# A change to a kernel

A Trainium2 kernel in raw Bass. Each change is traced through the code before it is run; then its result is given, and at the end why.

## The inputs

From the reference program:

~~~python
kernel_name = 'mk_early_fusion_embed_d1_tok_img768_r4_630dcc'
~~~

The reference program's inputs, by name, type and shape:

~~~text
x: float32 [16, 3, 128, 128]
x_txt: int32 [16, 128]
L0_tok_ln_weight: float32 [3840]
L0_tok_ln_bias: float32 [3840]
L0_tok_proj_weight: float32 [192, 3840]
L0_tok_proj_bias: float32 [192]
L0_txt_wte: float32 [50257, 192]
L0_txt_W_proj: float32 [512, 192]
L0_txt_ln_w: float32 [192]
L0_txt_ln_b: float32 [192]
L0_txt_W_val: float32 [512, 192]
L0_txt_W_out: float32 [192, 512]
L0_txt_trace0: float32 [8, 64, 64]
L0_attn_qkv_w: float32 [576, 192]
L0_attn_proj_w: float32 [192, 192]
L0_attn_proj_b: float32 [192]
L0_attn_rand_matrix: float32 [12, 16, 32]
L0_ffn_weight_t: int8 [192, 192]
L0_ffn_bias: float32 [192]
~~~

## The kernel

This version passes the check below. Parts that the changes do not touch are left out, as marked.

~~~python
from contextlib import ExitStack
import concourse.bass as bass
from concourse import mybir
ALU = mybir.AluOpType
ACT = mybir.ActivationFunctionType
AX = mybir.AxisListType
F32 = mybir.dt.float32
BF16 = mybir.dt.bfloat16
I32 = mybir.dt.int32
I8 = mybir.dt.int8
B, CH, IMG = 16, 3, 128
PATCH = 16
NW = IMG // PATCH
WIN = PATCH + 2
ROWS = CH * WIN
PIX = ROWS * WIN
PCH = -(-PIX // 128)
PK = PATCH * PATCH * 5 * CH
SEQ = 128
SPB = 8
TT = SEQ // SPB
D = 192
DA, DB = 128, D - 128
NHT, DT = 8, 64
HT = NHT * DT
NH, DH, M = 12, 16, 32
G = 3
HG = NH // G
GD, GM = HG * DH, HG * M
GO = GD + HG
NP = NW * NW
KB = PK // 8
ZB = PATCH // 2 * CH * WIN
TOK = NP + SEQ
PAIRS = B // 2
PT = 2 * TOK
EPS = 1e-5
ATT_EPS = 1e-12
ACT_SCALE = 0.02
EFF_SCALE = 0.02 * 0.01
LR, DECAY = 0.1, 0.99
MAGIC = 1.5 * 2.0 ** 23
def early_fusion_embed(nc, x, x_txt, ln_weight, ln_bias, proj_weight, proj_bias, wte, W_proj, ln_w, ln_b,
                       W_val, W_out, trace0, qkv_w, att_proj_w, att_proj_b, rand_matrix, ffn_w, ffn_b, out):
    with ExitStack() as ctx:
        def sb(name, shape, dt=F32):
            return ctx.enter_context(nc.sbuf_tensor(name, shape, dt))
        def sem(name):
            return ctx.enter_context(nc.semaphore(name))
        bank = [ctx.enter_context(nc.psum_tensor(f"bank{i}", [128, 512], F32)) for i in range(8)]
        ident = sb("ident", [128, 128])
        identb = sb("identb", [128, 128], BF16)
        ones = sb("ones", [128, 128])
        half = sb("half", [128, 16])
        kdiag = sb("kdiag", [GD, HG, M])
        edge = sb("edge", [128, B])
        inner = sb("inner", [128, 1])
        wqk = sb("wqk", [128, G, D])
        wv_a, wv_b = sb("wv_a", [DA, D]), sb("wv_b", [DB, D])
        wo_a, wo_b = sb("wo_a", [DA, D]), sb("wo_b", [DB, D])
        wqkT_a, wqkT_b = sb("wqkT_a", [DA, G * 128]), sb("wqkT_b", [DB, G * 128])
        wvoT_a, wvoT_b = sb("wvoT_a", [DA, 2 * D]), sb("wvoT_b", [DB + 1, 2 * D])
        headmask = sb("headmask", [128, GD])
        bdq, bdk = sb("bdq", [128, G, GM]), sb("bdk", [128, G, GM])
        ffn8_a, ffn8_b = sb("ffn8_a", [DA, D // 4], I32), sb("ffn8_b", [DB, D // 4], I32)
        ffnw_a, ffnw_b = sb("ffnw_a", [DA, D], BF16), sb("ffnw_b", [DB, D], BF16)
        fbias = sb("fbias", [128, D])
        norm = sb("norm", [128, 2, PK // 128])
        norm3 = sb("norm3", [128, 3, 2, PK // 128], BF16)
        sel = sb("sel", [6, 3, 128], BF16)
        junk = sb("junk", [128, PIX])
# ... lines 72 to 75 left out
        H = rows[:, 0:PAIRS * 3 * D].rearrange("p (t d) -> p t d", d=D)
# ... lines 77 to 93 left out
        mult = sb("mult", [128, PIX])
# ... lines 95 to 104 left out
        at = [0]
        def cut(parts, cols):
            lo = at[0]
            at[0] += cols
            return arena[0:parts, lo:at[0]]
        pw_a, pw_b = cut(DA, PK), cut(128, PK // 2)
        xc = cut(128, 2 * PCH * 128).rearrange("p (w n) -> p w n", w=2)
        xsq = cut(128, PIX)
        nrow = arena[0:6, at[0]:at[0] + PK // 2].bitcast(BF16)
# ... lines 114 to 116 left out
        U = cut(128, 4 * D).rearrange("p (j d) -> p j d", j=4)
        assert 2 * PCH * 128 >= PK // 2
        HP = arena[:, 14400 - NW * D:14400].rearrange("p (w d) -> p w d", w=NW)
        assert at[0] <= 14400 - NW * D
        at[0] = 0
# ... lines 122 to 142 left out
        ld = {n: sem(f"ld_{n}") for n in loads}
        ldpwa = [sem(f"ld_pwa{k}") for k in range(4)]
        ldx = [sem(f"ld_x{h}") for h in range(NW)]
        ldtok = [sem(f"ld_tok{t}") for t in range(TT + 2)]
        idx_zeroed, xp_zeroed, tr0_zeroed, bd_zeroed = sem("idx_zeroed"), sem("xp_zeroed"), sem("tr0_zeroed"), sem("bd_zeroed")
        dve_done, pool_done = sem("dve_done"), sem("pool_done")
        ident_ready, kdiag_ready, half_ready = sem("ident_ready"), sem("kdiag_ready"), sem("half_ready")
        ones_ready, edge_ready = sem("ones_ready"), sem("edge_ready")
        bd_ready, ffnw_ready, wp_ready, wf_ready, dg_ready = (
            sem("bd_ready"), sem("ffnw_ready"), sem("wp_ready"), sem("wf_ready"), sem("dg_ready"))
        norm3_ready = sem("norm3_ready")
        sel_ready, bc_mm, bc_read = sem("sel_ready"), sem("bc_mm"), sem("bc_read")
# ... lines 155 to 184 left out
        SHIFT = [(0, 0), (0, -1), (0, 1), (-1, 0), (1, 0)]
        def window(t4, dy, dx, rows=PATCH):
            return t4[:, :, 1 + dy:1 + dy + rows, 1 + dx:1 + dx + PATCH]
        def rows_of(col, t):
            lo = (SEQ, 0, 2 * SEQ)[t]
            return col[:, lo:lo + 128]
# ... lines 191 to 205 left out
        EARLY = list(batches())
        NE = len(EARLY)
        LATE = [([(wf_a[:, (4 * k + j) * 128:(4 * k + j + 1) * 128], j * DA) for j in range(4)],
# ... lines 209 to 211 left out
        TEXT_AT = {3: (0, 1), 5: (2, 3), 7: (4, 5, 6, 7)}
        def steps(eng, step):
            step(0, (True, False, False))
            step(1, (True, True, False))
            with eng.Fori(2, PAIRS, 1) as s:
                step(s, (True, True, True))
            step(PAIRS, (False, True, True))
            step(PAIRS + 1, (False, False, True))
        def wait_apart(eng, semaphore, count):
            eng.wait_ge(semaphore, count)
            eng.sem_inc(passed, 1)
        def freed(s, on, what):
            if not on[2]:
                return s + 1
            before = 3 * s - 4 if on[1] else 3 * s - 5
            order = ["proj", "v", "ffn"] if on[0] else ["proj", "ffn"]
            return before + order.index(what) + 1
        def freed6(s, on, what):
            if not on[2]:
                return s + 1
            return (2 * s - 2 if on[1] else 2 * s - 3) + ("proj", "v").index(what) + 1
        block = ctx.enter_context(nc.Block())
        @block.sync
        def _(sp):
            sp.dma_start(idx[:, 0:TT], x_txt.rearrange("b (s t) -> (b s) t", t=TT)).then_inc(ld["idx"], 16)
            sp.wait_ge(idx_zeroed, 1)
            sp.dma_start(idx[0:127, TT:TT + 2],
                         x_txt.rearrange("b (s t) -> (b s) t", t=TT)[1:128, 0:2]).then_inc(ld["idx2"], 16)
            for k in range(4):
                sl = slice(k * PK // 4, (k + 1) * PK // 4)
                sp.dma_start(pw_a[:, sl], proj_weight[0:DA, sl]).then_inc(ldpwa[k], 16)
            for k in range(2):
                sp.dma_start(pw_b[64 * k:64 * k + 64, :],
                             proj_weight[DA:D, k * PK // 2:(k + 1) * PK // 2]).then_inc(ld["pwb"], 16)
            sp.wait_ge(xp_zeroed, 4)
            for h in range(NW):
                y0, y1 = max(PATCH * h - 1, 0), min(PATCH * (h + 1) + 1, IMG)
                r0 = y0 - (PATCH * h - 1)
                for c in range(CH):
                    sp.dma_start(xp4[h * B:(h + 1) * B, c, r0:r0 + y1 - y0, 1:1 + IMG],
                                 x[:, c, y0:y1, :]).then_inc(ldx[h], 16)
            for b in range(B):
                if b == 0:
                    sp.wait_ge(hp_ready, NW)
                lo = (b % 2) * NP
                sp.dma_start(H[lo:lo + NP, 3 * (b // 2), :],
                             HP[b::B, :, :]).then_inc(regrouped[b // 2], 16)
            def step(s, on):
                if on[2]:
                    p = s - 2
                    sp.wait_ge(rows_freed, freed(s, on, "ffn"))
                    sp.dma_start(out[bass.ds(2 * p, 2), 0:NP, :],
                                 H[:, bass.ds(3 * p, 1), :].rearrange("p t d -> p (t d)")).then_inc(stored, 16)
                    sp.dma_start(out[bass.ds(2 * p, 2), NP:TOK, :].rearrange("b n d -> n b d"),
                                 H[:, bass.ds(3 * p + 1, 2), :]).then_inc(stored, 16)
            steps(sp, step)
            sp.wait_ge(stored, 32 * PAIRS)
        @block.scalar
        def _(act):
            act.dma_start(norm[:, 0, :], ln_weight.rearrange("(p k) -> p k", p=128)).then_inc(ld["norm"], 16)
            act.dma_start(norm[:, 1, :], ln_bias.rearrange("(p k) -> p k", p=128)).then_inc(ld["norm"], 16)
            act.dma_start(lnwt[:, :], ln_w.rearrange("(a k) -> a k", a=1).broadcast_to([128, D])).then_inc(ld["lnt"], 16)
            act.dma_start(lnbt[:, :], ln_b.rearrange("(a k) -> a k", a=1).broadcast_to([128, D])).then_inc(ld["lnt"], 16)
            act.dma_start(wp[:, :, 0:D], W_proj.rearrange("(j p) d -> p j d", p=128)).then_inc(ld["wp"], 16)
            act.wait_ge(norm3_ready, 3)
            for a in range(2):
                for q in range(3):
                    act.dma_start(nrow[3 * a + q:3 * a + q + 1, :],
                                  norm3[64 * a:64 * a + 64, q, :, :].rearrange("p v k -> p (v k)")).then_inc(ld["nrow"], 16)
            act.dma_start(wval[:, :, :], W_val.rearrange("(j p) d -> p j d", p=128)).then_inc(ld["wval"], 16)
            act.dma_start(wout_a[:, :], W_out[0:DA, :]).then_inc(ld["wout"], 16)
            act.dma_start(wout_b[:, :], W_out[DA:D, :]).then_inc(ld["wout"], 16)
            act.wait_ge(tr0_zeroed, 1)
            for e in range(2):
                act.dma_start(tr0[e * DT:(e + 1) * DT, :, e * DT:(e + 1) * DT],
                              trace0.rearrange("(j e) p q -> e p j q", e=2)[e]).then_inc(ld["tr0"], 16)
            for k in range(2):
                act.dma_start(wqk[k * GD:(k + 1) * GD, :, :],
                              qkv_w[k * D:(k + 1) * D, :].rearrange("(g p) d -> p g d", p=GD)).then_inc(ld["wqk"], 16)
            act.dma_start(wv_a[:, :], qkv_w[2 * D:2 * D + DA, :]).then_inc(ld["wv"], 16)
            act.dma_start(wv_b[:, :], qkv_w[2 * D + DA:3 * D, :]).then_inc(ld["wv"], 16)
            act.dma_start(wo_a[:, :], att_proj_w[0:DA, :]).then_inc(ld["wo"], 16)
            act.dma_start(wo_b[:, :], att_proj_w[DA:D, :]).then_inc(ld["wo"], 16)
            act.dma_start(pb_a[:, :], proj_bias[0:DA].rearrange("(k a) -> k a", a=1)).then_inc(ld["pb"], 16)
            act.dma_start(pb_b[:, :], proj_bias[DA:D].rearrange("(k a) -> k a", a=1)).then_inc(ld["pb"], 16)
            act.wait_ge(bd_zeroed, 2)
            for t, lo in ((bdq, 0), (bdk, GD)):
                for h in range(HG):
                    act.dma_start(t[lo + h * DH:lo + (h + 1) * DH, :, h * M:(h + 1) * M],
                                  rand_matrix.rearrange("(g h) d m -> h d g m", h=HG)[h]).then_inc(ld["rand"], 16)
            act.dma_start(ffn8_a[:, :], ffn_w[0:DA, :]).then_inc(ld["ffnw"], 16)
            act.dma_start(ffn8_b[:, :], ffn_w[DA:D, :]).then_inc(ld["ffnw"], 16)
            act.dma_start(fbias[:, :], ffn_b.rearrange("(a k) -> a k", a=1).broadcast_to([128, D])).then_inc(ld["fbias"], 16)
            act.dma_start(wvoT_b[DB:DB + 1, D:2 * D], att_proj_b.rearrange("(a k) -> a k", a=1)).then_inc(ld["aob"], 16)
            for n, (what, src, dst) in enumerate(EARLY):
# ... lines 307 to 321 left out
            def chain_copy(n, pairs):
                act.wait_ge(chain_mm, n)
                for dst, src in pairs:
                    ins = nc.scalar.copy(dst, src)
                ins.then_inc(chain_ready, 1)
# ... lines 327 to 330 left out
            for n, (src, dst) in enumerate(LATE[0:3]):
                act.wait_ge(wt_mm, NE + n + 1)
                nc.scalar.copy(dst, bank[(0, 1, 4, 6)[n]][:, :].rearrange("p (j d) -> p j d", d=dst.shape[2])).then_inc(wt_evac, 1)
            def patch_squares(w):
                act.wait_ge(xc_ready, w + 1)
                if w >= 1:
                    act.wait_ge(pv_ready, w)
                nc.scalar.activation(xsq, xc[:, w % 2, 0:PIX], ACT.Square).then_inc(xsq_ready, 1)
            def patch_evac(w):
                for k in range(2):
                    act.wait_ge(px_mm, 2 * w + k + 1)
                    if w >= 2 and k == 0:
                        act.wait_ge(pm_mm, w - 1)
                    nc.scalar.copy(xcT[:, w % 2, 4 * k:4 * k + 4, :].rearrange("p c n -> p (c n)"),
                                   bank[6 + k][:, :]).then_inc(px_evac, 1)
# ... lines 346 to 357 left out
            def step(s, on):
# ... lines 359 to 377 left out
                if on[0]:
                    for g in range(G):
                        act.wait_ge(qk_mm, 3 * s + g + 1)
                        z = bank[4 + g % 2]
                        nc.scalar.activation(Sq[GD:128, g, :], z[0:GD, 0:PT], ACT.Square)
                        nc.scalar.copy(Sq[0:GD, g, :], z[0:GD, 0:PT]).then_inc(q_split, 1)
                    for g in range(G):
                        act.wait_ge(k_copied, 3 * s + g + 1)
                        nc.scalar.activation(Sk[0:GD, g, :], Sk[GD:128, g, :], ACT.Square).then_inc(k_squared, 1)
                    act.wait_ge(v_mm, s + 1)
                    nc.scalar.copy(va[:, 0:2, :, 0:GD],
# ... lines 389 to 398 left out
        def _(pool):
            chain = [0]
            def link(ins):
                chain[0] += 1
                ins.then_inc(pool_done, 1)
                pool.wait_ge(pool_done, chain[0])
            nc.gpsimd.memset(idx[:, TT:TT + 2], 0).then_inc(idx_zeroed, 1)
            link(nc.gpsimd.memset(ident[:, :], 0.0))
            nc.gpsimd.affine_select(out=ident[:, :], in_=ident[:, :], compare_op=ALU.not_equal, fill=1.0, base=0,
                                    pattern=[[-1, 128]], channel_multiplier=1).then_inc(ident_ready, 1)
            link(nc.gpsimd.memset(sel[:, :, :], 1.0))
            flat = sel[:, :, :].rearrange("p a n -> p (a n)")
            nc.gpsimd.affine_select(out=flat[:, 0:192], in_=flat[:, 0:192], compare_op=ALU.is_ge, fill=0.0, base=2,
                                    pattern=[[0, 192]], channel_multiplier=-1).then_inc(sel_ready, 1)
            nc.gpsimd.affine_select(out=flat[:, 192:384], in_=flat[:, 192:384], compare_op=ALU.is_ge, fill=0.0, base=-3,
                                    pattern=[[0, 192]], channel_multiplier=1).then_inc(sel_ready, 1)
            for t in range(TT + 2):
                if t == 0:
                    pool.wait_ge(ld["idx"], 16)
                if t == TT:
                    pool.wait_ge(ld["idx2"], 16)
                pool.indirect_dma_start(tok[:, t, :], None, wte,
                                        bass.IndirectOffsetOnAxis(idx[:, t:t + 1], 0)).then_inc(ldtok[t], 16)
            nc.gpsimd.memset(half[:, :], -0.5).then_inc(half_ready, 1)
            link(nc.gpsimd.memset(kdiag[:, :, :], -0.125))
            link(nc.gpsimd.affine_select(out=kdiag[:, :, :], in_=kdiag[:, :, :], compare_op=ALU.is_ge, fill=0.0,
                                         base=0, pattern=[[-DH, HG], [0, M]], channel_multiplier=1))
            nc.gpsimd.affine_select(out=kdiag[:, :, :], in_=kdiag[:, :, :], compare_op=ALU.is_ge, fill=0.0,
                                    base=DH - 1, pattern=[[DH, HG], [0, M]],
                                    channel_multiplier=-1).then_inc(kdiag_ready, 1)
            link(nc.gpsimd.memset(edge[:, :], 1.0))
            nc.gpsimd.affine_select(out=edge[:, :], in_=edge[:, :], compare_op=ALU.not_equal, fill=0.0,
                                    base=-(SPB - 1), pattern=[[-SPB, B]], channel_multiplier=1).then_inc(edge_ready, 1)
            nc.gpsimd.memset(xc[:, :, PIX:PCH * 128], 0.0).then_inc(xc_padded, 1)
            pool.wait_ge(half_ready, 1)
            for g in range(TT // 4):
                pool.wait_ge(ts_ready, 4 * g + 4)
                sl = slice(4 * g, 4 * g + 4)
                link(nc.gpsimd.tensor_scalar(tve[:, sl], tmv[:, sl, 1], EPS, None, ALU.add))
                nc.gpsimd.tensor_tensor(trs[:, sl], tve[:, sl], half[:, 0:4], ALU.pow).then_inc(tr_ready, 1)
            link(nc.gpsimd.memset(mult[:, :], 0.0))
            for n, (dy, dx) in enumerate(SHIFT):
                v = window(mult4, dy, dx)
                ins = nc.gpsimd.tensor_scalar(v, v, 1.0, None, ALU.add)
                if n < 4:
                    link(ins)
            ins.then_inc(mult_ready, 1)
            for w in range(NW):
                pool.wait_ge(pv_ready, w + 1)
                link(nc.gpsimd.tensor_scalar(pve[:, w:w + 1], pvar[:, w:w + 1], EPS, None, ALU.add))
                nc.gpsimd.tensor_tensor(prs[:, w:w + 1], pve[:, w:w + 1], half[:, 0:1], ALU.pow).then_inc(pr_ready, 1)
            pool.wait_ge(ld["fbias"], 16)
            fb3 = fbias[:, :].rearrange("p (a d) -> p a d", a=1).broadcast_to([128, 3, D])
            def step(s, on):
                if on[0]:
                    wait_apart(pool, ln1_mv, s + 1)
                    nc.gpsimd.tensor_scalar(ve1, mv1[:, :, 1], EPS, None, ALU.add).then_inc(ln1_ve, 1)
                    pool.wait_ge(ln1_ve, s + 1)
                    nc.gpsimd.tensor_tensor(rs1, ve1, half[:, 0:3], ALU.pow).then_inc(ln1_rstd, 1)
                if on[2]:
                    wait_apart(pool, ln2_mv, s - 1)
                    nc.gpsimd.tensor_scalar(ve2, mv2[:, :, 1], EPS, None, ALU.add).then_inc(ln2_ve, 1)
                    pool.wait_ge(ln2_ve, s - 1)
                    nc.gpsimd.tensor_tensor(rs2, ve2, half[:, 0:3], ALU.pow).then_inc(ln2_rstd, 1)
                    nc.gpsimd.tensor_tensor(hb, H[:, bass.ds(3 * (s - 2), 3), :], fb3, ALU.add).then_inc(hb_ready, 1)
            steps(pool, step)
        @block.vector
        def _(dve):
            chain = [0]
            def link(ins):
                chain[0] += 1
                ins.then_inc(dve_done, 1)
                dve.wait_ge(dve_done, chain[0])
            nc.vector.memset(xp[:, :, 0:1], 0.0).then_inc(xp_zeroed, 1)
            nc.vector.memset(xp[:, :, IMG + 1:IMG + 2], 0.0).then_inc(xp_zeroed, 1)
            nc.vector.memset(xp4[0:B, :, 0, 1:1 + IMG], 0.0).then_inc(xp_zeroed, 1)
            nc.vector.memset(xp4[96:128, :, WIN - 1, 1:1 + IMG], 0.0).then_inc(xp_zeroed, 1)
            dve.wait_ge(ld["norm"], 32)
            for q in range(3):
                nc.vector.tensor_copy(norm3[:, q], norm[:, :, :]).then_inc(norm3_ready, 1)
                dve.wait_ge(norm3_ready, q + 1)
                if q < 2:
                    link(nc.vector.tensor_tensor(norm[:, :, :], norm[:, :, :], norm3[:, q], ALU.subtract))
            nc.vector.memset(tr0[:, :, :], 0.0).then_inc(tr0_zeroed, 1)
            nc.vector.memset(bdq[:, :, :], 0.0).then_inc(bd_zeroed, 1)
            nc.vector.memset(bdk[:, :, :], 0.0).then_inc(bd_zeroed, 1)
            nc.vector.memset(xh[:, :, D:D + 1], 1.0).then_inc(xh_set, 1)
            nc.vector.memset(xhT_a[:, :, 0:1], 0.0).then_inc(xhT_zeroed, 1)
            nc.vector.memset(xhT_b[:, :, 0:1], 0.0).then_inc(xhT_zeroed, 1)
            nc.vector.memset(wf_a[:, :], 0.0).then_inc(wf_zeroed, 1)
            nc.vector.memset(wf_b[:, :], 0.0).then_inc(wf_zeroed, 1)
            def weigh(n):
                pw, c, cst = (pw_a, n, cst_a) if n < 8 else (pw_b, n - 8, cst_b)
                if n >= 8:
                    dve.wait_ge(ld["pwb"], 32)
                elif n % 2 == 0:
                    dve.wait_ge(ldpwa[n // 2], 16)
                p = pw[:, c * KB:(c + 1) * KB]
                dve.wait_ge(bc_mm, n + 1)
                link(nc.vector.tensor_tensor_reduce(junk[:, 0:KB], p, bank[3 + 2 * (n % 3)][:, 0:KB], 1.0, 0.0,
                                                    ALU.mult, ALU.add, cst[:, 2 + c:3 + c]))
                nc.vector.tensor_tensor(p, p, bank[2 + 2 * (n % 3)][:, 0:KB], ALU.mult).then_inc(bc_read, 1)
            for n in range(8):
                weigh(n)
            dve.wait_ge(ld["wp"], 16)
# ... lines 504 to 506 left out
                                               ALU.mult, ALU.add, wp[:, j, D:D + 1])
                ins = nc.vector.tensor_tensor(wp[:, j, 0:D], wp[:, j, 0:D], lnwt[:, :], ALU.mult)
            ins.then_inc(wp_ready, 1)
            for n in range(8, 12):
                weigh(n)
            dve.wait_ge(edge_ready, 1)
            link(nc.vector.tensor_reduce(inner[:, :], edge[:, :], AX.X, ALU.min))
            dve.wait_ge(xh_set, 1)
            def text_stats(g):
                for t in range(4 * g, 4 * g + 4):
                    dve.wait_ge(ldtok[t], 16)
                    ins = nc.vector.bn_stats(tst[:, t, :], tok[:, t, :])
                link(ins)
                for t in range(4 * g, 4 * g + 4):
                    nc.vector.bn_aggr(tmv[:, t, :], tst[:, t, :]).then_inc(ts_ready, 1)
            def text_norm(g):
                dve.wait_ge(tr_ready, g + 1)
                dve.wait_ge(ts_ready, 4 * g + 4)
                for t in range(4 * g, 4 * g + 4):
                    ins = nc.vector.tensor_scalar(xh[:, t, 0:D], tok[:, t, :], tmv[:, t, 0:1], trs[:, t:t + 1],
                                                  ALU.subtract, ALU.mult)
                if g == TT // 4 - 1:
                    link(ins)
                    ins = nc.vector.tensor_scalar(xhm[:, :, :], xh[:, TT - 2:TT, :], inner[:, 0:1], None, ALU.mult)
                ins.then_inc(xh_ready, 1)
            def fold(pw, wf4, rows, copies):
                src = pw.rearrange("p (i j s c) -> p s c i j", i=rows, j=PATCH, s=5)
                for n in copies:
                    v = window(wf4, *SHIFT[n], rows)
                    ins = nc.vector.tensor_tensor(v, v, src[:, n], ALU.add)
                    if n < 4:
                        link(ins)
                return ins
            wfa4 = wf_a[:, 0:PIX].rearrange("p (r c s) -> p c r s", c=CH, s=WIN)
            wfb4 = wf_b[:, ZB:ZB + PIX].rearrange("p (r c s) -> p c r s", c=CH, s=WIN)
            text_stats(0)
            dve.wait_ge(wf_zeroed, 2)
            dve.wait_ge(bc_read, 12)
            fold(pw_a, wfa4, PATCH, (0, 1))
            text_stats(1)
            text_norm(0)
            text_stats(2)
            text_norm(1)
            text_stats(3)
            text_norm(2)
            fold(pw_a, wfa4, PATCH, (2,))
            text_norm(3)
            fold(pw_a, wfa4, PATCH, (3, 4)).then_inc(wf_ready, 1)
            fold(pw_b, wfb4, PATCH // 2, range(5)).then_inc(wf_ready, 1)
            nc.vector.tensor_reduce(cst_a[:, 0:1], cst_a[:, 2:10], AX.X, ALU.add)
            link(nc.vector.tensor_reduce(cst_b[:, 0:1], cst_b[:, 2:6], AX.X, ALU.add))
            dve.wait_ge(ld["pb"], 32)
            nc.vector.tensor_tensor(cst_a[:, 1:2], cst_a[:, 0:1], pb_a[:, :], ALU.add)
            link(nc.vector.tensor_tensor(cst_b[0:DB, 0:1], cst_b[0:DB, 0:1], pb_b[:, :], ALU.add))
            dve.wait_ge(ident_ready, 1)
            nc.vector.tensor_scalar(dg_a[:, :], ident[:, :], cst_a[:, 1:2], None, ALU.mult)
            nc.vector.tensor_scalar(dg_b[0:DB, :], ident[0:DB, 0:DB], cst_b[0:DB, 0:1], None, ALU.mult)
            nc.vector.tensor_scalar(dg_b[DB:128, :], ident[DB:128, DB:128], cst_b[DB:128, 0:1], None,
                                    ALU.mult).then_inc(dg_ready, 1)
            nc.vector.memset(ones[:, :], 1.0).then_inc(ones_ready, 1)
            link(nc.vector.memset(trT[:, :, :], 0.0))
            def attention_constants():
                dve.wait_ge(ld["rand"], 16 * 2 * HG)
                dve.wait_ge(kdiag_ready, 1)
                kd = kdiag[:, :, :].rearrange("p h m -> p (h m)")
                nc.vector.tensor_scalar(bdq[0:GD, :, :], bdq[0:GD, :, :], 0.5, None, ALU.mult)
                nc.vector.tensor_scalar(bdk[GD:128, :, :], bdk[GD:128, :, :], 0.5, None, ALU.mult)
                for g in range(G):
                    nc.vector.tensor_copy(bdq[GD:128, g, :], kd)
                    ins = nc.vector.tensor_copy(bdk[0:GD, g, :], kd)
                ins.then_inc(bd_ready, 1)
                dve.wait_ge(ld["ffnw"], 32)
                nc.vector.tensor_copy(ffnw_a[:, :], ffn8_a[:, :].bitcast(I8))
                nc.vector.tensor_copy(ffnw_b[:, :], ffn8_b[:, :].bitcast(I8)).then_inc(ffnw_ready, 1)
                nc.vector.tensor_copy(identb[:, :], ident[:, :]).then_inc(ident_ready, 1)
                link(nc.vector.memset(headmask[:, :], 0.0))
                for h in range(HG):
                    ins = nc.vector.memset(headmask[h * M:(h + 1) * M, h * DH:(h + 1) * DH], 1.0)
                link(ins)
            def patch_centre(w):
# ... lines 587 to 597 left out
                nc.vector.tensor_scalar(xc[:, w % 2, 0:PIX].rearrange("p (r s) -> p r s", s=WIN), win,
                                        nmu[:, w:w + 1], None, ALU.add).then_inc(xc_ready, 1)
            def patch_var(w):
                dve.wait_ge(xsq_ready, w + 1)
                nc.vector.tensor_tensor_reduce(junk[:, :], xsq, mult[:, :], 1.0 / PK, 0.0, ALU.mult, ALU.add,
                                               pvar[:, w:w + 1]).then_inc(pv_ready, 1)
            def patch_out(w):
                dve.wait_ge(pr_ready, w + 1)
                dve.wait_ge(pm_mm, w + 1)
                nc.vector.scalar_tensor_tensor(out=HP[:, w, :], in0=bank[4 + w % 2][:, 0:D], scalar=prs[:, w:w + 1],
                                               in1=cbc[:, :], op0=ALU.mult, op1=ALU.add).then_inc(hp_ready, 1)
            def trace_step():
                dve.wait_ge(chain_mm, 2)
                dve.wait_ge(wt_evac, NE)
                for e in range(2):
                    lo, hi = e * DT, (e + 1) * DT
                    ins = nc.vector.scalar_tensor_tensor(
                        out=trT[lo:hi, :, lo:hi],
                        in0=bank[0][lo:hi, :].rearrange("p (j q) -> p j q", j=4)[:, :, lo:hi],
                        scalar=LR / (B * (SEQ - 2)), in1=tr0T[lo:hi, :, lo:hi], op0=ALU.mult, op1=ALU.add)
                ins.then_inc(chain_ready, 1)
            patch_centre(0)
            dve.wait_ge(wt_mm, NE + 4)
            dve.wait_ge(wt_evac, NE + 3)
            nc.vector.tensor_tensor(wfT[:, :, DA:D], wfT[:, :, DA:D],
                                    bank[6][:, :].rearrange("p (j d) -> p j d", d=DB), ALU.add).then_inc(wfT_ready, 1)
# ... lines 624 to 639 left out
            def step(s, on):
# ... lines 641 to 671 left out
                if on[0]:
                    for g in range(G):
                        dve.wait_ge(qk_mm, 3 * s + g + 1)
                        z = bank[4 + g % 2]
                        nc.vector.tensor_copy(Sk[GD:128, g, :], z[GD:128, 0:PT]).then_inc(k_copied, 1)
                if on[2]:
                    dve.wait_ge(ln2_rstd, s - 1)
# ... lines 679 to 682 left out
                    dve.wait_ge(xn2_ready, s - 1)
                    nc.vector.tensor_scalar(xn2, xn2, 1.0 / ACT_SCALE, MAGIC, ALU.mult, ALU.add).then_inc(xr_ready, 1)
                    dve.wait_ge(xr_ready, 2 * s - 3)
                    nc.vector.tensor_scalar(xn2, xn2, MAGIC + 127.0, MAGIC - 128.0, ALU.min, ALU.max).then_inc(xr_ready, 1)
                    dve.wait_ge(xr_ready, 2 * s - 2)
                    nc.vector.tensor_scalar(q8[:, :], xn2, MAGIC, None, ALU.subtract).then_inc(q8_ready, 1)
                if on[1]:
                    dve.wait_ge(kv_mm, s)
# ... lines 691 to 699 left out
                    nc.vector.reciprocal(rden[:, 1:3], bank[5][:, 0:2 * G * GO].rearrange(
                        "p (t g n) -> p t g n", t=2, g=G)[:, :, :, GD:GO]).then_inc(rden_ready, 1)
                    dve.wait_ge(out_mm, 2 * s)
                    nc.vector.reciprocal(rden[:, 0], tiles[0].rearrange("p (g n) -> p g n", g=G)[:, :, GD:GO]).then_inc(
                        rden_ready, 1)
                    for t in (1, 2, 0):
                        dve.wait_ge(rden_ready, 2 * s - 1 if t else 2 * s)
                        ins = nc.vector.scalar_tensor_tensor(
                            out=orow[:, t, :].rearrange("p (g h d) -> p g h d", g=G, h=HG),
# ... lines 709 to 712 left out
                if on[2]:
# ... lines 714 to 717 left out
                    nc.vector.scalar_tensor_tensor(out=Hp[:, 2, :], in0=bank[1][:, 0:D], scalar=EFF_SCALE,
                                                   in1=hb[:, 2, :], op0=ALU.mult, op1=ALU.add).then_inc(rows_freed, 1)
                if on == (True, True, False):
                    for p in range(2, PAIRS):
# ... lines 722 to 724 left out
        def _(pe):
            def turn(dst, src, lo=0, idt=ident):
                n = src.shape[0]
                return nc.tensor.transpose(dst, src, idt[lo:lo + n, lo:lo + n])
            def spread(n):
                if n >= 3:
                    pe.wait_ge(bc_read, n - 2)
                c, which = n % 4, (0, 2, 1)[n // 4]
                for k in range(2):
                    ins = nc.tensor.matmul(bank[2 + 2 * (n % 3) + k][:, 0:KB], sel[:, which, :],
                                           nrow4[:, k, 16 * c:16 * c + 16, :], start=True, stop=True)
                ins.then_inc(bc_mm, 1)
            need = {"wqk": [("wqk", 32)], "wvo": [("wv", 32), ("wo", 32)], "wval": [("wval", 16)],
                    "wout": [("wout", 32)], "tr0": [("tr0", 32)]}
            def early(n):
                what, src, dst = EARLY[n]
                for name, count in need.get(what, []):
                    pe.wait_ge(ld[name], count)
                if what == "wp":
                    pe.wait_ge(wp_ready, 1)
                if n >= 2:
                    pe.wait_ge(wt_evac, n - 1)
                for a, c in src:
                    ins = turn(bank[n % 2][0:a.shape[1], c:c + a.shape[0]], a)
                ins.then_inc(wt_mm, 1)
            pe.wait_ge(sel_ready, 2)
            pe.wait_ge(ld["nrow"], 96)
            for n in range(12):
                spread(n)
                if n == 0:
                    pe.wait_ge(ident_ready, 1)
                if n >= 4:
                    early(n - 4)
            for n in range(8, NE):
                early(n)
            pe.wait_ge(bc_read, 12)
            for g in range(TT // 4):
                pe.wait_ge(xh_ready, g + 1)
                for k, (lo, hi) in enumerate(((0, DA), (DA, D + 1))):
                    if g >= 1:
                        pe.wait_ge(tt_evac, 2 * g + k - 1)
                    for t in range(4):
                        ins = turn(bank[4 + k][0:hi - lo, t * 128:(t + 1) * 128], xh[:, 4 * g + t, lo:hi])
                    ins.then_inc(tt_mm, 1)
                for t in range(4 * g, 4 * g + 4):
                    if t == TT - 2:
                        pe.wait_ge(ldtok[TT], 16)
                    if t == TT - 1:
                        pe.wait_ge(ldtok[TT + 1], 16)
                    elif t + 2 < TT:
                        pe.wait_ge(ldtok[t + 2], 16)
                    q = xh[:, t, :] if t < TT - 2 else xhm[:, t - (TT - 2), :]
                    nc.tensor.matmul(bank[2][:, 0:D], q[:, 0:DA], tok[:, t + 2, :], start=(t == 0), stop=(t == TT - 1))
                    ins = nc.tensor.matmul(bank[3][0:DB + 1, 0:D], q[:, DA:D + 1], tok[:, t + 2, :],
                                           start=(t == 0), stop=(t == TT - 1))
            ins.then_inc(c_mm, 1)
            def text_rows(p):
                if p == 0:
                    pe.wait_ge(chain_ready, 4)
                if p >= 2:
                    pe.wait_ge(tx_evac, p - 1)
                for b in (2 * p, 2 * p + 1):
                    ins = accumulate(bank[p % 2][:, (b % 2) * D:(b % 2 + 1) * D],
                                     [(xhT_a[:, b, 0:SEQ], gs_a[:, :]), (xhT_b[:, b, 0:SEQ], gs_b[:, :])])
                ins.then_inc(tx_mm, 1)
            def patch_turn(w):
                pe.wait_ge(xc_ready, w + 1)
                for k in range(2):
                    if w >= 1:
                        pe.wait_ge(px_evac, 2 * w + k - 1)
                    for c in range(4):
                        j = 4 * k + c
                        ins = turn(bank[6 + k][:, c * 128:(c + 1) * 128], xc[:, w % 2, j * 128:(j + 1) * 128])
                    ins.then_inc(px_mm, 1)
            def patch_mul(w):
                pe.wait_ge(px_evac, 2 * w + 2)
                if w == 0:
                    pe.wait_ge(wfT_ready, 1)
                if w == 1:
                    pe.wait_ge(cbc_ready, 1)
                if w >= 2:
                    pe.wait_ge(hp_ready, w - 1)
                for j in range(PCH):
                    ins = nc.tensor.matmul(bank[4 + w % 2][:, 0:D], xcT[:, w % 2, j, :], wfT[:, j, :],
                                           start=(j == 0), stop=(j == PCH - 1))
                ins.then_inc(pm_mm, 1)
            def accumulate(dst, pairs):
                for n, (a, b) in enumerate(pairs):
                    ins = nc.tensor.matmul(dst, a, b, start=(n == 0), stop=(n == len(pairs) - 1))
                return ins
            def chain_a():
                pe.wait_ge(cs_ready, 1)
                accumulate(bank[2][:, :], [(cs_a[:, 0:DA], wpT_a[:, :]), (cs_b[:, 0:DA], wpT_b[:, :])])
                accumulate(bank[3][0:DB, :], [(cs_a[:, DA:D], wpT_a[:, :]),
                                              (cs_b[:, DA:D], wpT_b[:, :])]).then_inc(chain_mm, 1)
            def chain_b():
                pe.wait_ge(chain_ready, 1)
                pe.wait_ge(wt_evac, NE + 1)
                for j in range(4):
                    sl = slice(j * 128, (j + 1) * 128)
                    ins = accumulate(bank[0][:, sl], [(wvalT_a[:, sl], m1_a[:, sl]), (wvalT_b[:, sl], m1_b[:, sl])])
                ins.then_inc(chain_mm, 1)
            def chain_c():
                pe.wait_ge(chain_ready, 2)
                for j in range(4):
                    ins = accumulate(bank[2 + j // 2][:, (j % 2) * D:(j % 2 + 1) * D], [(trT[:, j, :], woutT[:, j, :])])
                ins.then_inc(chain_mm, 1)
            def chain_d():
                pe.wait_ge(chain_ready, 3)
                pe.wait_ge(wt_evac, NE + 2)
                accumulate(bank[0][:, 0:D], [(wp[:, j, 0:DA], U[:, j, :]) for j in range(4)])
                accumulate(bank[1][0:DB + 1, 0:D],
                           [(wp[:, j, DA:D + 1], U[:, j, :]) for j in range(4)]).then_inc(chain_mm, 1)
            chain_a()
            for n, (src, dst) in enumerate(LATE):
                if n < 2:
                    pe.wait_ge(wf_ready, 1)
                    pe.wait_ge(wt_evac, NE)
                else:
                    pe.wait_ge(wf_ready, 2)
                    pe.wait_ge(tt_evac, TT // 2)
                for a, c in src:
                    lo = 64 * (n == 3)
# ... lines 848 to 851 left out
            nc.tensor.matmul(bank[5][:, 0:DA], ones[:, :], dg_a[:, :], start=True, stop=True)
            nc.tensor.matmul(bank[5][:, DA:D], ones[:, :], dg_b[:, :], start=True, stop=True).then_inc(cbc_mm, 1)
            pe.wait_ge(xc_padded, 1)
            pe.wait_ge(wfT_ready, 1)
# ... lines 856 to 875 left out
            def turn_rows(what, dst_sem):
                for k, (lo, hi) in enumerate(((0, DA), (DA, D))):
                    for t in range(3):
                        ins = turn(rows_of(bank[6 + k][0:hi - lo, :], t), what[:, t, lo:hi])
                    ins.then_inc(dst_sem, 1)
# ... lines 881 to 984 left out
_INS = ["x", "x_txt", "L0_tok_ln_weight", "L0_tok_ln_bias", "L0_tok_proj_weight", "L0_tok_proj_bias", "L0_txt_wte",
        "L0_txt_W_proj", "L0_txt_ln_w", "L0_txt_ln_b", "L0_txt_W_val", "L0_txt_W_out", "L0_txt_trace0",
        "L0_attn_qkv_w", "L0_attn_proj_w", "L0_attn_proj_b", "L0_attn_rand_matrix", "L0_ffn_weight_t", "L0_ffn_bias"]
_OUT = ((B, TOK, D), "float32")
def kernel(**inputs):
# ... lines 990 to 995 left out
    for name in _INS:
# ... lines 997 to 1000 left out
        args.append(nc.dram_tensor(f"in_{name}_dram", a.shape, _mybir.dt.from_np(a.dtype), kind="ExternalInput").ap())
    dt = _mybir.dt.from_np(_np.dtype(_OUT[1]))
    args.append(nc.dram_tensor("out_dram", _OUT[0], dt, kind="ExternalOutput").ap())
# ... lines 1004 to 1007 left out
~~~

## The check

Each version is built for the chip and then run in the instruction-level simulator with its race detector on. The run must end, and the outputs must be finite and agree with the reference within bounds. A version can fail by a data race, a semaphore race, a deadlock, NaN or inf, wrong values, a read of memory that it has not written, or a refusal by the build. The simulator fills memory that was never written with NaN and refuses most reads of bytes that still belong to an earlier tile.

## Change 1, to the kernel above

~~~diff
--- before.py
+++ after.py
@@ -52,7 +52,7 @@
         identb = sb("identb", [128, 128], BF16)
         ones = sb("ones", [128, 128])
         half = sb("half", [128, 16])
-        kdiag = sb("kdiag", [GD, HG, M])
+        kdiag = sb("kdiag", [128, HG, M])
         edge = sb("edge", [128, B])
         inner = sb("inner", [128, 1])
         wqk = sb("wqk", [128, G, D])
@@ -61,6 +61,7 @@
         wqkT_a, wqkT_b = sb("wqkT_a", [DA, G * 128]), sb("wqkT_b", [DB, G * 128])
         wvoT_a, wvoT_b = sb("wvoT_a", [DA, 2 * D]), sb("wvoT_b", [DB + 1, 2 * D])
         headmask = sb("headmask", [128, GD])
+        rnd = sb("rnd", [128, G, M])
         bdq, bdk = sb("bdq", [128, G, GM]), sb("bdk", [128, G, GM])
         ffn8_a, ffn8_b = sb("ffn8_a", [DA, D // 4], I32), sb("ffn8_b", [DB, D // 4], I32)
         ffnw_a, ffnw_b = sb("ffnw_a", [DA, D], BF16), sb("ffnw_b", [DB, D], BF16)
@@ -144,7 +145,7 @@
         ldpwa = [sem(f"ld_pwa{k}") for k in range(4)]
         ldx = [sem(f"ld_x{h}") for h in range(NW)]
         ldtok = [sem(f"ld_tok{t}") for t in range(TT + 2)]
-        idx_zeroed, xp_zeroed, tr0_zeroed, bd_zeroed = sem("idx_zeroed"), sem("xp_zeroed"), sem("tr0_zeroed"), sem("bd_zeroed")
+        idx_zeroed, xp_zeroed, tr0_zeroed = sem("idx_zeroed"), sem("xp_zeroed"), sem("tr0_zeroed")
         dve_done, pool_done = sem("dve_done"), sem("pool_done")
         ident_ready, kdiag_ready, half_ready = sem("ident_ready"), sem("kdiag_ready"), sem("half_ready")
         ones_ready, edge_ready = sem("ones_ready"), sem("edge_ready")
@@ -230,16 +231,29 @@
             if not on[2]:
                 return s + 1
             return (2 * s - 2 if on[1] else 2 * s - 3) + ("proj", "v").index(what) + 1
+        def rows_bank(n):
+            return 2 + 2 * (n % 3) if n < 8 else 6
+        def norm_rows(eng, a):
+            for q in range(3):
+                eng.wait_ge(norm3_ready, q + 1)
+                eng.dma_start(nrow[3 * a + q:3 * a + q + 1, :],
+                              norm3[64 * a:64 * a + 64, q, :, :].rearrange("p v k -> p (v k)")).then_inc(ld["nrow"], 16)
         block = ctx.enter_context(nc.Block())
         @block.sync
         def _(sp):
             sp.dma_start(idx[:, 0:TT], x_txt.rearrange("b (s t) -> (b s) t", t=TT)).then_inc(ld["idx"], 16)
+            sp.dma_start(norm[:, 0, :], ln_weight.rearrange("(p k) -> p k", p=128)).then_inc(ld["norm"], 16)
             sp.wait_ge(idx_zeroed, 1)
             sp.dma_start(idx[0:127, TT:TT + 2],
                          x_txt.rearrange("b (s t) -> (b s) t", t=TT)[1:128, 0:2]).then_inc(ld["idx2"], 16)
-            for k in range(4):
+            def load_pw(k):
                 sl = slice(k * PK // 4, (k + 1) * PK // 4)
                 sp.dma_start(pw_a[:, sl], proj_weight[0:DA, sl]).then_inc(ldpwa[k], 16)
+            load_pw(0)
+            load_pw(1)
+            norm_rows(sp, 0)
+            load_pw(2)
+            load_pw(3)
             for k in range(2):
                 sp.dma_start(pw_b[64 * k:64 * k + 64, :],
                              proj_weight[DA:D, k * PK // 2:(k + 1) * PK // 2]).then_inc(ld["pwb"], 16)
@@ -268,16 +282,18 @@
             sp.wait_ge(stored, 32 * PAIRS)
         @block.scalar
         def _(act):
-            act.dma_start(norm[:, 0, :], ln_weight.rearrange("(p k) -> p k", p=128)).then_inc(ld["norm"], 16)
             act.dma_start(norm[:, 1, :], ln_bias.rearrange("(p k) -> p k", p=128)).then_inc(ld["norm"], 16)
             act.dma_start(lnwt[:, :], ln_w.rearrange("(a k) -> a k", a=1).broadcast_to([128, D])).then_inc(ld["lnt"], 16)
             act.dma_start(lnbt[:, :], ln_b.rearrange("(a k) -> a k", a=1).broadcast_to([128, D])).then_inc(ld["lnt"], 16)
             act.dma_start(wp[:, :, 0:D], W_proj.rearrange("(j p) d -> p j d", p=128)).then_inc(ld["wp"], 16)
-            act.wait_ge(norm3_ready, 3)
-            for a in range(2):
-                for q in range(3):
-                    act.dma_start(nrow[3 * a + q:3 * a + q + 1, :],
-                                  norm3[64 * a:64 * a + 64, q, :, :].rearrange("p v k -> p (v k)")).then_inc(ld["nrow"], 16)
+            norm_rows(act, 1)
+            for k in range(2):
+                act.dma_start(wqk[k * GD:(k + 1) * GD, :, :],
+                              qkv_w[k * D:(k + 1) * D, :].rearrange("(g p) d -> p g d", p=GD)).then_inc(ld["wqk"], 16)
+            act.dma_start(wv_a[:, :], qkv_w[2 * D:2 * D + DA, :]).then_inc(ld["wv"], 16)
+            act.dma_start(wv_b[:, :], qkv_w[2 * D + DA:3 * D, :]).then_inc(ld["wv"], 16)
+            act.dma_start(wo_a[:, :], att_proj_w[0:DA, :]).then_inc(ld["wo"], 16)
+            act.dma_start(wo_b[:, :], att_proj_w[DA:D, :]).then_inc(ld["wo"], 16)
             act.dma_start(wval[:, :, :], W_val.rearrange("(j p) d -> p j d", p=128)).then_inc(ld["wval"], 16)
             act.dma_start(wout_a[:, :], W_out[0:DA, :]).then_inc(ld["wout"], 16)
             act.dma_start(wout_b[:, :], W_out[DA:D, :]).then_inc(ld["wout"], 16)
@@ -285,20 +301,11 @@
             for e in range(2):
                 act.dma_start(tr0[e * DT:(e + 1) * DT, :, e * DT:(e + 1) * DT],
                               trace0.rearrange("(j e) p q -> e p j q", e=2)[e]).then_inc(ld["tr0"], 16)
-            for k in range(2):
-                act.dma_start(wqk[k * GD:(k + 1) * GD, :, :],
-                              qkv_w[k * D:(k + 1) * D, :].rearrange("(g p) d -> p g d", p=GD)).then_inc(ld["wqk"], 16)
-            act.dma_start(wv_a[:, :], qkv_w[2 * D:2 * D + DA, :]).then_inc(ld["wv"], 16)
-            act.dma_start(wv_b[:, :], qkv_w[2 * D + DA:3 * D, :]).then_inc(ld["wv"], 16)
-            act.dma_start(wo_a[:, :], att_proj_w[0:DA, :]).then_inc(ld["wo"], 16)
-            act.dma_start(wo_b[:, :], att_proj_w[DA:D, :]).then_inc(ld["wo"], 16)
             act.dma_start(pb_a[:, :], proj_bias[0:DA].rearrange("(k a) -> k a", a=1)).then_inc(ld["pb"], 16)
             act.dma_start(pb_b[:, :], proj_bias[DA:D].rearrange("(k a) -> k a", a=1)).then_inc(ld["pb"], 16)
-            act.wait_ge(bd_zeroed, 2)
-            for t, lo in ((bdq, 0), (bdk, GD)):
-                for h in range(HG):
-                    act.dma_start(t[lo + h * DH:lo + (h + 1) * DH, :, h * M:(h + 1) * M],
-                                  rand_matrix.rearrange("(g h) d m -> h d g m", h=HG)[h]).then_inc(ld["rand"], 16)
+            for k in range(2):
+                act.dma_start(rnd[k * GD:(k + 1) * GD, :, :],
+                              rand_matrix.rearrange("(g h) d m -> (h d) g m", h=HG)).then_inc(ld["rand"], 16)
             act.dma_start(ffn8_a[:, :], ffn_w[0:DA, :]).then_inc(ld["ffnw"], 16)
             act.dma_start(ffn8_b[:, :], ffn_w[DA:D, :]).then_inc(ld["ffnw"], 16)
             act.dma_start(fbias[:, :], ffn_b.rearrange("(a k) -> a k", a=1).broadcast_to([128, D])).then_inc(ld["fbias"], 16)
@@ -421,11 +428,13 @@
                                         bass.IndirectOffsetOnAxis(idx[:, t:t + 1], 0)).then_inc(ldtok[t], 16)
             nc.gpsimd.memset(half[:, :], -0.5).then_inc(half_ready, 1)
             link(nc.gpsimd.memset(kdiag[:, :, :], -0.125))
-            link(nc.gpsimd.affine_select(out=kdiag[:, :, :], in_=kdiag[:, :, :], compare_op=ALU.is_ge, fill=0.0,
-                                         base=0, pattern=[[-DH, HG], [0, M]], channel_multiplier=1))
-            nc.gpsimd.affine_select(out=kdiag[:, :, :], in_=kdiag[:, :, :], compare_op=ALU.is_ge, fill=0.0,
-                                    base=DH - 1, pattern=[[DH, HG], [0, M]],
-                                    channel_multiplier=-1).then_inc(kdiag_ready, 1)
+            for k in range(2):
+                half_k = kdiag[k * GD:(k + 1) * GD, :, :]
+                link(nc.gpsimd.affine_select(out=half_k, in_=half_k, compare_op=ALU.is_ge, fill=0.0,
+                                             base=0, pattern=[[-DH, HG], [0, M]], channel_multiplier=1))
+                nc.gpsimd.affine_select(out=half_k, in_=half_k, compare_op=ALU.is_ge, fill=0.0,
+                                        base=DH - 1, pattern=[[DH, HG], [0, M]],
+                                        channel_multiplier=-1).then_inc(kdiag_ready, 1)
             link(nc.gpsimd.memset(edge[:, :], 1.0))
             nc.gpsimd.affine_select(out=edge[:, :], in_=edge[:, :], compare_op=ALU.not_equal, fill=0.0,
                                     base=-(SPB - 1), pattern=[[-SPB, B]], channel_multiplier=1).then_inc(edge_ready, 1)
@@ -480,8 +489,6 @@
                 if q < 2:
                     link(nc.vector.tensor_tensor(norm[:, :, :], norm[:, :, :], norm3[:, q], ALU.subtract))
             nc.vector.memset(tr0[:, :, :], 0.0).then_inc(tr0_zeroed, 1)
-            nc.vector.memset(bdq[:, :, :], 0.0).then_inc(bd_zeroed, 1)
-            nc.vector.memset(bdk[:, :, :], 0.0).then_inc(bd_zeroed, 1)
             nc.vector.memset(xh[:, :, D:D + 1], 1.0).then_inc(xh_set, 1)
             nc.vector.memset(xhT_a[:, :, 0:1], 0.0).then_inc(xhT_zeroed, 1)
             nc.vector.memset(xhT_b[:, :, 0:1], 0.0).then_inc(xhT_zeroed, 1)
@@ -493,11 +500,12 @@
                     dve.wait_ge(ld["pwb"], 32)
                 elif n % 2 == 0:
                     dve.wait_ge(ldpwa[n // 2], 16)
+                lo = rows_bank(n)
                 p = pw[:, c * KB:(c + 1) * KB]
                 dve.wait_ge(bc_mm, n + 1)
-                link(nc.vector.tensor_tensor_reduce(junk[:, 0:KB], p, bank[3 + 2 * (n % 3)][:, 0:KB], 1.0, 0.0,
+                link(nc.vector.tensor_tensor_reduce(junk[:, 0:KB], p, bank[lo + 1][:, 0:KB], 1.0, 0.0,
                                                     ALU.mult, ALU.add, cst[:, 2 + c:3 + c]))
-                nc.vector.tensor_tensor(p, p, bank[2 + 2 * (n % 3)][:, 0:KB], ALU.mult).then_inc(bc_read, 1)
+                nc.vector.tensor_tensor(p, p, bank[lo][:, 0:KB], ALU.mult).then_inc(bc_read, 1)
             for n in range(8):
                 weigh(n)
             dve.wait_ge(ld["wp"], 16)
@@ -507,8 +515,6 @@
                                                ALU.mult, ALU.add, wp[:, j, D:D + 1])
                 ins = nc.vector.tensor_tensor(wp[:, j, 0:D], wp[:, j, 0:D], lnwt[:, :], ALU.mult)
             ins.then_inc(wp_ready, 1)
-            for n in range(8, 12):
-                weigh(n)
             dve.wait_ge(edge_ready, 1)
             link(nc.vector.tensor_reduce(inner[:, :], edge[:, :], AX.X, ALU.min))
             dve.wait_ge(xh_set, 1)
@@ -540,18 +546,20 @@
             wfa4 = wf_a[:, 0:PIX].rearrange("p (r c s) -> p c r s", c=CH, s=WIN)
             wfb4 = wf_b[:, ZB:ZB + PIX].rearrange("p (r c s) -> p c r s", c=CH, s=WIN)
             text_stats(0)
+            text_stats(1)
+            text_norm(0)
+            weigh(8)
+            text_stats(2)
+            text_norm(1)
+            weigh(9)
+            text_stats(3)
+            text_norm(2)
+            weigh(10)
+            text_norm(3)
+            weigh(11)
             dve.wait_ge(wf_zeroed, 2)
             dve.wait_ge(bc_read, 12)
-            fold(pw_a, wfa4, PATCH, (0, 1))
-            text_stats(1)
-            text_norm(0)
-            text_stats(2)
-            text_norm(1)
-            text_stats(3)
-            text_norm(2)
-            fold(pw_a, wfa4, PATCH, (2,))
-            text_norm(3)
-            fold(pw_a, wfa4, PATCH, (3, 4)).then_inc(wf_ready, 1)
+            fold(pw_a, wfa4, PATCH, range(5)).then_inc(wf_ready, 1)
             fold(pw_b, wfb4, PATCH // 2, range(5)).then_inc(wf_ready, 1)
             nc.vector.tensor_reduce(cst_a[:, 0:1], cst_a[:, 2:10], AX.X, ALU.add)
             link(nc.vector.tensor_reduce(cst_b[:, 0:1], cst_b[:, 2:6], AX.X, ALU.add))
@@ -566,14 +574,16 @@
             nc.vector.memset(ones[:, :], 1.0).then_inc(ones_ready, 1)
             link(nc.vector.memset(trT[:, :, :], 0.0))
             def attention_constants():
-                dve.wait_ge(ld["rand"], 16 * 2 * HG)
-                dve.wait_ge(kdiag_ready, 1)
-                kd = kdiag[:, :, :].rearrange("p h m -> p (h m)")
-                nc.vector.tensor_scalar(bdq[0:GD, :, :], bdq[0:GD, :, :], 0.5, None, ALU.mult)
-                nc.vector.tensor_scalar(bdk[GD:128, :, :], bdk[GD:128, :, :], 0.5, None, ALU.mult)
-                for g in range(G):
-                    nc.vector.tensor_copy(bdq[GD:128, g, :], kd)
-                    ins = nc.vector.tensor_copy(bdk[0:GD, g, :], kd)
+                dve.wait_ge(ld["rand"], 32)
+                dve.wait_ge(kdiag_ready, 2)
+                for t, lo in ((bdq, 0), (bdk, GD)):
+                    for g in range(G):
+                        nc.vector.scalar_tensor_tensor(
+                            out=t[lo:lo + GD, g, :].rearrange("p (h m) -> p h m", h=HG),
+                            in0=rnd[lo:lo + GD, g, :].unsqueeze(1).broadcast_to([GD, HG, M]), scalar=-4.0,
+                            in1=kdiag[lo:lo + GD, :, :], op0=ALU.mult, op1=ALU.mult)
+                        ins = nc.vector.tensor_copy(t[GD - lo:128 - lo, g, :].rearrange("p (h m) -> p h m", h=HG),
+                                                    kdiag[GD - lo:128 - lo, :, :])
                 ins.then_inc(bd_ready, 1)
                 dve.wait_ge(ld["ffnw"], 32)
                 nc.vector.tensor_copy(ffnw_a[:, :], ffn8_a[:, :].bitcast(I8))
@@ -728,10 +738,10 @@
                 return nc.tensor.transpose(dst, src, idt[lo:lo + n, lo:lo + n])
             def spread(n):
                 if n >= 3:
-                    pe.wait_ge(bc_read, n - 2)
+                    pe.wait_ge(bc_read, n - 2 if n <= 8 else n)
                 c, which = n % 4, (0, 2, 1)[n // 4]
                 for k in range(2):
-                    ins = nc.tensor.matmul(bank[2 + 2 * (n % 3) + k][:, 0:KB], sel[:, which, :],
+                    ins = nc.tensor.matmul(bank[rows_bank(n) + k][:, 0:KB], sel[:, which, :],
                                            nrow4[:, k, 16 * c:16 * c + 16, :], start=True, stop=True)
                 ins.then_inc(bc_mm, 1)
             need = {"wqk": [("wqk", 32)], "wvo": [("wv", 32), ("wo", 32)], "wval": [("wval", 16)],
@@ -749,15 +759,14 @@
                 ins.then_inc(wt_mm, 1)
             pe.wait_ge(sel_ready, 2)
             pe.wait_ge(ld["nrow"], 96)
-            for n in range(12):
+            pe.wait_ge(ident_ready, 1)
+            for n in range(9):
                 spread(n)
-                if n == 0:
-                    pe.wait_ge(ident_ready, 1)
-                if n >= 4:
-                    early(n - 4)
-            for n in range(8, NE):
+                if n >= 3:
+                    early(n - 3)
+            for n in range(6, NE):
                 early(n)
-            pe.wait_ge(bc_read, 12)
+            pe.wait_ge(bc_read, 8)
             for g in range(TT // 4):
                 pe.wait_ge(xh_ready, g + 1)
                 for k, (lo, hi) in enumerate(((0, DA), (DA, D + 1))):
@@ -777,6 +786,8 @@
                     nc.tensor.matmul(bank[2][:, 0:D], q[:, 0:DA], tok[:, t + 2, :], start=(t == 0), stop=(t == TT - 1))
                     ins = nc.tensor.matmul(bank[3][0:DB + 1, 0:D], q[:, DA:D + 1], tok[:, t + 2, :],
                                            start=(t == 0), stop=(t == TT - 1))
+                if g < 3:
+                    spread(9 + g)
             ins.then_inc(c_mm, 1)
             def text_rows(p):
                 if p == 0:
~~~

### Trace

1. The diff, hunk by hunk.
- `kdiag` grows from [64, 4, 32] to [128, 4, 32].
- New SBUF tensor `rnd`, [128, 3, 32].
- `bd_zeroed` is removed.
- `rows_bank(n)` gives banks 2, 4, 6, 2, 4, 6, 2, 4 for n = 0..7 and 6 for n = 8..11. `norm_rows(eng, a)` waits on `norm3_ready` and loads three `nrow` rows.
- SP loads `norm[:, 0, :]` and runs `norm_rows(sp, 0)` between the `pw_a` quarters.
- ACT keeps `norm[:, 1, :]`, runs `norm_rows(act, 1)`, and loads `wqk`, `wv`, `wo` earlier.
- Two DMAs into `rnd` replace eight into `bdq`/`bdk` on `ld["rand"]`.
- Pool runs the `kdiag` selects per 64-partition half; `kdiag_ready` reaches 2.
- The `bdq`/`bdk` memsets go.
- `weigh` takes its banks from `rows_bank`.
- `weigh(8..11)` move between the text stages; the `pw_a` folds follow them.
- `attention_constants` builds `bdq`/`bdk` from `rnd` and `kdiag`.
- `spread` has a new `bc_read` count and new banks.
- PE: `spread(0..8)`, then `bc_read >= 8`, then `spread(9 + g)` in the text loop.

2. `ld["norm"]` now gets 16 from SP and 16 from ACT. DVE waits `dve.wait_ge(ld["norm"], 32)`, the full total. `ld["nrow"]` gets 3 × 16 from each queue and PE waits for 96, again the full total. The Trainium skill, "DMA: Bandwidth & Descriptors", says only the full count means all data landed; both waits are full counts.

3. Can `norm3_ready >= q + 1` be met by the wrong write? DVE does `tensor_copy(norm3[:, q], ...).then_inc(norm3_ready, 1)` and then `dve.wait_ge(norm3_ready, q + 1)` before the next copy. The values 1, 2, 3 therefore belong to q = 0, 1, 2. The later subtract reads `norm3[:, q]` and writes only `norm`, so the DMA read meets no writer. SP issues its `norm` load before it blocks in `norm_rows`, and ACT likewise, so no cycle forms.

4. Bank reuse among `spread(0..8)`. `spread(3)` writes banks 2/3 after `bc_read >= 1`, the end of `weigh(0)`. `spread(7)` writes banks 4/5 after 5, `weigh(4)`. `spread(8)` writes banks 6/7 after 6, `weigh(5)`, the last reader of 6/7. In `weigh`, the read of `bank[lo + 1]` is linked before the read of `bank[lo]` that increments, so one increment covers both banks.

5. `spread(9)`, `(10)`, `(11)` write banks 6/7 and wait for `bc_read` 9, 10, 11, which are `weigh(8)`, `(9)`, `(10)`. Each is the previous reader of those banks. `weigh(n)` waits `bc_mm >= n + 1`; PE still issues spreads in order 0..11, so count n + 1 is `spread(n)`.

6. The text loop writes banks 4/5 (transposes) and 2/3 (accumulation). Their last readers are `weigh(7)` for 4/5 and `weigh(6)` for 2/3. `pe.wait_ge(bc_read, 8)` covers both. The open group in banks 2/3 starts at t = 0 and ends at t = 15. The `start=True` spreads in between go to banks 6/7. The Trainium skill, "PSUM — Partial Sum Buffer", says such a matmul clears bits only in the bank of its output, so the sums survive.

7. `ins.then_inc(c_mm, 1)`: `spread` assigns `ins` in its own scope, and g = 3 calls no spread. The increment stays on the t = 15 matmul into bank 3.

8. Deadlock between PE and DVE, with TT = 16 and g = 0..3.
- g = 0: PE needs `xh_ready >= 1` from `text_norm(0)`, which comes before `weigh(8)`. `weigh(8)` needs `bc_mm >= 9`, given before the loop. `spread(9)` then gets `bc_read` 9.
- g = 1: `text_norm(1)` precedes `weigh(9)`, which needs `spread(9)`, issued in g = 0. `spread(10)` gets 10.
- g = 2: `text_norm(2)`, `weigh(10)`, `spread(11)`.
- g = 3: `text_norm(3)` precedes `weigh(11)`.
Before the loop, `early(0..5)` is interleaved one step sooner. Its `wp_ready` wait comes after `weigh(0..7)` on DVE, which needs `spread(7)`. `early(0..4)` now precede `spread(7)` or follow it directly: `early(3)` comes after `spread(6)`, `early(4)` after `spread(7)`. A cycle needs "wp" among `EARLY[0..3]`. In the passing order `early(0..2)` precede `spread(7)`, so those three are not "wp". `EARLY[3]` comes from `batches`, which is left out. The ACT loop that gives `wt_evac` is left out too.

9. Who writes banks 6/7 after `spread(11)`? The old `bc_read >= 12` on PE is gone. The `LATE` batches go to banks `(0, 1, 4, 6)[n]`, so n = 3 writes bank 6. It waits `wf_ready >= 2`, and n = 0 already waits `wf_ready >= 1`. Both increments come from folds after `dve.wait_ge(bc_read, 12)`. That orders `weigh(11)` before bank 6 and before `patch_turn`. `chain_a` runs earlier but writes only banks 2/3.

10. `nrow` lives in `arena` at the offset of `xsq`'s end, and PE now reads it later, up to `spread(11)`. The cuts that share those columns are left out (lines 114 to 116, 122 to 142). Of the printed names, `xcT` is written after `px_mm` and ACT's copy into `U` comes after `chain_mm`, both downstream of `wf_ready`, hence after `weigh(11)`, which waited for `spread(11)`. Anything written during the text loop depends on the omitted lines.

11. The folds read `pw_a` and `pw_b` after `bc_read >= 12` and `wf_zeroed >= 2`. `fold` links n < 4 and returns n = 4, which carries `wf_ready`. In `weigh`, the `cst_a` and `cst_b` columns are written by linked reduces. The links that separated old folds from text stages are all still inside `fold`.

12. `kdiag`. The memset of all 128 partitions is linked. For each k the first select is linked and the second increments `kdiag_ready`; the halves are disjoint. For k = 0 the selects keep p − 16h ≥ 0 and 15 + 16h − p ≥ 0, the block diagonal. For k = 1 the operand starts at partition 64. If the channel index counted from partition 0, the second test would zero the whole half. The Trainium skill does not say which origin `affine_select` uses. With the index counted within the operand, the half equals k = 0.

13. `rnd`: `"(g h) d m -> (h d) g m"` gives [64, 3, 32]. The stride of h is 16 × 32 and of d is 32, so the merge is uniform. Two DMAs give 32, matching `dve.wait_ge(ld["rand"], 32)`.

14. Values: rnd × (−4.0) × (−0.125) = 0.5 × rnd on the diagonal blocks, zero elsewhere, as before. For `bdq`, lo = 0: product on 0:64, copy on 64:128. For `bdk`, lo = 64: product on 64:128, copy on `GD - 64 : 128 - 64` = 0:64. Every byte is written, so the removed memsets and `bd_zeroed` leave no gap. Both SBUF inputs start at `lo`, the same quadrant, as the Trainium skill, "VectorE: DVE Perf Modes", requires. The writes are disjoint. `bd_ready` rides on the last DVE instruction, and the next instructions touch `ffnw`.

15. Space grows by 384 bytes per partition for `rnd`; `kdiag` keeps its 512 bytes per row.

16. Weighing. No printed line shows a certain fault. The riskiest new access is `spread(9 + g)` writing banks 6/7 while DVE reads them, closed by `pe.wait_ge(bc_read, n - 2 if n <= 8 else n)`. The open points are the index origin in step 12, `EARLY[3]` in step 8 and the `arena` sharing in step 10. The forecast is a pass.

Verdict before the run: it passes the check (chance of passing: 66 in 100).

### Result

The version failed with a data race.

~~~text
RaceCondition: Serialization hazard (Pool instruction with Q7 core 4 reading SBUF partitions 64-79 then Pool instruction with Q7 core 0 reading SBUF partitions 64-79): the earlier instruction completes at semaphore $130 >= 16 and engine Pool has only waited for $130 >= 0 when the current instruction issues; two Q7 cores both reading, or both writing, the same 16 SBUF partitions at the same time can corrupt data and hang the Pool engine (seen on trn2 hardware). Make the Pool engine wait for the earlier instruction's completion before it issues the current one.
Earlier instruction:
I-528 :  PL DMACopy out=[dt.float32@rows_set:[[6544, 128], [1, 192]]] in=[dt.float32@in_L0_txt_wte_dram_set:[[192, 50257], [1, 192]], dt.int32@idx_set:[[18, 128], [1, 1]], R[Pool_last_index_526]] queue=qPoolDynamic mode=Copy oob_is_err=True cce_op=AluOpType.bypass single_packet=False ant_dge_precooked=False  update:S[ld_tok0]+=16
Current instruction:
I-587 :  PL TensorScalarAffineSelect out=[dt.float32@kdiag_set+8192:[[128, 64], [1, 128]]] in=[R[Pool_zero], dt.float32@kdiag_set+8192:[[128, 64], [1, 128]]] base=0 pattern=[[-16, 4], [0, 32]] channel_multiplier=1 compare_op=AluOpType.is_ge fill_value=nan  update:S[pool_done]++1
~~~

## Trying a fix

I-528 is the first token gather: it reads `idx` over 128 partitions, core 4 taking 64-79, and completes at `ld_tok0` >= 16. Pool never waits for that. I-587 is the linked k = 1 select. Its operand `kdiag[k * GD:(k + 1) * GD, :, :]` starts at partition 64 (the +8192 elements are 64 × 128), and cores count from that start, so core 0 reads 64-79 too. The change set this off with `half_k`; formerly every printed Pool operand began at 0. The later `edge` memset meets the same core shift, as the last k = 1 select is not linked. Waiting for all 18 gathers would leave that. A repair must build both halves with operands starting at 0. Testing p - 16h, the kept ranges are 0..15 and 64..79, which four linked full-height selects can make.

~~~diff
--- before.py
+++ after.py
@@ -429,11 +429,10 @@
             nc.gpsimd.memset(half[:, :], -0.5).then_inc(half_ready, 1)
             link(nc.gpsimd.memset(kdiag[:, :, :], -0.125))
-            for k in range(2):
-                half_k = kdiag[k * GD:(k + 1) * GD, :, :]
-                link(nc.gpsimd.affine_select(out=half_k, in_=half_k, compare_op=ALU.is_ge, fill=0.0,
-                                             base=0, pattern=[[-DH, HG], [0, M]], channel_multiplier=1))
-                nc.gpsimd.affine_select(out=half_k, in_=half_k, compare_op=ALU.is_ge, fill=0.0,
-                                        base=DH - 1, pattern=[[DH, HG], [0, M]],
-                                        channel_multiplier=-1).then_inc(kdiag_ready, 1)
+            for base, fill in ((-GD, 0.0), (-DH, -0.125), (0, 0.0)):
+                link(nc.gpsimd.affine_select(out=kdiag[:, :, :], in_=kdiag[:, :, :], compare_op=ALU.is_ge, fill=fill,
+                                             base=base, pattern=[[-DH, HG], [0, M]], channel_multiplier=1))
+            nc.gpsimd.affine_select(out=kdiag[:, :, :], in_=kdiag[:, :, :], compare_op=ALU.is_ge, fill=0.0,
+                                    base=GD + DH - 1, pattern=[[DH, HG], [0, M]],
+                                    channel_multiplier=-1).then_inc(kdiag_ready, 1)
             link(nc.gpsimd.memset(edge[:, :], 1.0))
             nc.gpsimd.affine_select(out=edge[:, :], in_=edge[:, :], compare_op=ALU.not_equal, fill=0.0,
@@ -576,5 +575,5 @@
             def attention_constants():
                 dve.wait_ge(ld["rand"], 32)
-                dve.wait_ge(kdiag_ready, 2)
+                dve.wait_ge(kdiag_ready, 1)
                 for t, lo in ((bdq, 0), (bdk, GD)):
                     for g in range(G):
~~~

Every printed Pool operand again starts at partition 0, so core 4 alone serves 64-79 in gathers, selects and the `edge` memset. The selects zero below 64, restore -0.125 below 16, zero below 0, and zero above 79; both diagonals remain. `kdiag_ready` now totals 1, matched by DVE, and no space is added. The remaining risk is a fault hidden so far: the longer life of `nrow` in `arena`, or the left-out order of `EARLY`. A pass is more likely than not. Chance of passing: 77 in 100.

The patched version passed the check.

The run confirms that four full-height `kdiag` selects and one `kdiag_ready` count pass; it was not on a chip. The patch cures the fault and gives up only the per-half selects. Against change 1 it adds one `pool_done` wait, since three selects are now linked instead of two. "four linked full-height selects" is false: three are linked, the fourth increments `kdiag_ready`. "Pool never waits for that" holds up to I-587; later `ts_ready` implies `ldtok[0]`. No run tested the `edge` clash alone. "A repair must build both halves with operands starting at 0" is too strong: waiting for the gathers to complete before the first k = 1 select, and linking the last one, would also keep the cores apart.

## Why change 1 failed

The rule comes from the message: two Q7 cores must not both read, or both write, the same 16 partitions at once. Consecutive Pool instructions are no barrier between cores, and `link` waits only on `pool_done`. In the original kernel the `kdiag` selects started at partition 0, so each core stayed on its own partitions. A chip can be harmed: this overlap can corrupt data and hang the Pool engine, as seen on trn2.

The trace in hindsight. Step 12 went wrong. It noted "For k = 1 the operand starts at partition 64" and asked only about the index origin. It closed the ordering with "the halves are disjoint", which compares the selects only with each other. It never asked whether reads of different tensors, `idx` and `kdiag`, can conflict, and it never listed the Pool instructions still in flight, though the gather loop stands just above the block.

Step 16's "No printed line shows a certain fault" is therefore false. Step 10's claim that `chain_mm` is "downstream of `wf_ready`" is not shown for the first increment: `chain_a()` runs before PE's wait on `wf_ready`, and the lines that raise `cs_ready` are left out.

The reported fault does not depend on the index origin. The patched version starts every `kdiag` select at partition 0, so its pass leaves that question untested.

To carry over. When a change gives a Pool instruction an operand whose start partition differs from that of other Pool operands, list the earlier Pool instructions not yet waited for, indirect DMAs included, and the later ones. Check for a completion wait wherever two different Q7 cores would both read, or both write, the same 16 partitions, even in different tensors.
